# A change to a kernel

A Trainium2 kernel in raw Bass. Each change is traced through the code before it is run; then its result is given, and at the end why.

## The inputs

From the reference program:

~~~python
kernel_name = 'mk_gnn_resnorm_d1_gnn_r32_58c10a'
_drawn_inputs = setup_inputs
def setup_inputs(seed: int=0):
    np.random.seed(seed)
    _w = jnp.asarray
    def _rec_inputs():
        import jax
        import jax.numpy as jnp
        _gk = jax.random.key(seed)
        x = -8.776e-05 + 1 * jax.random.normal(jax.random.fold_in(_gk, 1), (50000, 256), jnp.float32)
        src = jax.random.randint(jax.random.fold_in(_gk, 2), (25000,), 0, 50000, jnp.int32)
        dst = jnp.minimum((50000 * jax.random.uniform(jax.random.fold_in(_gk, 3), (25000,)) ** 2.0).astype(jnp.int32), 49999)
        _o = jnp.argsort(dst, stable=True)
        src = src[_o]
        dst = dst[_o]
        edge_attr_256 = 2.93046e-05 + 1.00006 * jax.random.normal(jax.random.fold_in(_gk, 11), (25000, 256), jnp.float32)
        return (x, src, dst, edge_attr_256)
    x, src, dst, edge_attr_256 = _rec_inputs()
    def _L0_gnn_setup():
        import jax, jax.numpy as jnp
        import numpy as np
        N, E, D = (625, 10000, 256)
        H, C = (8, 32)
        key = jax.random.key(seed)
        ks = jax.random.split(key, 12)
        s = 1.0 / np.sqrt(D)
        return {'x': jax.random.normal(ks[0], (N, D), jnp.float32), 'edge_index': jax.random.randint(ks[1], (2, E), 0, N, jnp.int64), 'edge_attr': jax.random.normal(ks[2], (E, D), jnp.float32), 'Wq': jax.random.normal(ks[3], (D, H * C), jnp.float32) * s, 'bq': jnp.zeros((H * C,), jnp.float32), 'Wk': jax.random.normal(ks[4], (D, H * C), jnp.float32) * s, 'bk': jnp.zeros((H * C,), jnp.float32), 'Wv': jax.random.normal(ks[5], (D, H * C), jnp.float32) * s, 'bv': jnp.zeros((H * C,), jnp.float32), 'We': jax.random.normal(ks[6], (D, H * C), jnp.float32) * s, 'Ws': jax.random.normal(ks[7], (D, H * C), jnp.float32) * s, 'bs': jnp.zeros((H * C,), jnp.float32)}
    _L0_gnn_all = _L0_gnn_setup()
    _L0_gnn_in = {k: v for k, v in _L0_gnn_all.items() if k in ('Wq', 'bq', 'Wk', 'bk', 'Wv', 'bv', 'We', 'Ws', 'bs')}
    del _L0_gnn_all
    return {'x': x, 'src': src, 'dst': dst, 'edge_attr_256': edge_attr_256, 'L0_gnn_Wq': _L0_gnn_in['Wq'], 'L0_gnn_bq': _L0_gnn_in['bq'], 'L0_gnn_Wk': _L0_gnn_in['Wk'], 'L0_gnn_bk': _L0_gnn_in['bk'], 'L0_gnn_Wv': _L0_gnn_in['Wv'], 'L0_gnn_bv': _L0_gnn_in['bv'], 'L0_gnn_We': _L0_gnn_in['We'], 'L0_gnn_Ws': _L0_gnn_in['Ws'], 'L0_gnn_bs': _L0_gnn_in['bs']}
def setup_inputs(seed=0):
    import zlib
    import numpy as np
    out = dict(_drawn_inputs(seed))
    spreads = {'L0_gnn_bq': (0.0, 0.67),
     'L0_gnn_bk': (0.0, 0.8),
     'L0_gnn_bv': (0.0, 0.1),
     'L0_gnn_bs': (0.0, 0.1)}
    factors = {}
    for name, (base, spread) in spreads.items():
        noise = np.random.default_rng([zlib.crc32(name.encode()), seed]).standard_normal(out[name].shape)
        drawn = base * np.exp(spread * noise) if base else spread * noise
        out[name] = jnp.asarray(drawn.astype(out[name].dtype))
    for name, factor in factors.items():
        out[name] = (out[name] * factor).astype(out[name].dtype)
    return out
~~~

## The kernel

This version passes the check below. Parts that the changes do not touch are left out, as marked.

~~~python
from contextlib import ExitStack
import numpy as np
import concourse.bass as bass
from concourse import mybir
P = 128
D = 256
KC = D // P
H = 8
C = D // H
N = 50000
E = 25000
NG = 4
EG = 4
NODE_GROUPS = -(-N // (P * NG))
EDGE_GROUPS = -(-E // (P * EG))
NP = NODE_GROUPS * P * NG
TILES = EDGE_GROUPS * EG
EP = TILES * P
ENTRIES = 2 * TILES
EB = 4
EW = ENTRIES // EB
HC = C + 1
Q = H * HC
DIRECT = 37
NEAR = DIRECT * 2 * EG
TOP_DMAS, ROW_DMAS = 2, 2
SKIP = float(1 << 20)
FAR = 1.5e38
EPS = 1e-5
TINY = 1e-16
# ... lines 31 to 37 stand in the diff
RMV = 3
RZ = 36
LAG = 8
FLAG_STEPS = 7
FRONT = 14
PER_SLOT = 4
SIGNALS = 12
SCATTER_FROM = 48
LATE = 11
SLOTS_FIRST = 7
FLAGS_FROM = 8
MARKS_FROM = 40
BOTH = 60
assert RZ % SIGNALS == 0 and EDGE_GROUPS % FLAG_STEPS == 0 and ENTRIES % EB == 0 and EW <= P
# ... lines 52 to 58 left out
def over(eng, sem, value):
    if value > 0:
        eng.wait_ge(sem, value)
# ... lines 62 to 65 left out
def build(nc, xt, xrows, et, slots, dst_row, flag_rows, cols, edge_ends, entry_cols, entry_row,
# ... lines 67 to 69 left out
    with ExitStack() as ctx:
        def sb(name, shape, dt=F32):
            return ctx.enter_context(nc.sbuf_tensor(name, shape, dt))
        def sem(name):
# ... lines 74 to 80 stand in the diff
        w_kv = [sb(f"w_kv{i}", [P, KC, 2 * D], F32R) for i in range(2)]
        w_q = [sb(f"w_q{i}", [P, KC, Q], F32R) for i in range(2)]
# ... lines 83 to 89 stand in the diff
        where = sb("where", [P, TILES], I32)
        xT = sb("xT", [P, RX, KC, NG, P])
        y = sb("y", [P, RY, NG, D])
# ... lines 93 to 101 left out
        sd = [sb(f"sd{i}", [P, 2 + RD, D], F32R) for i in range(2)]
        kv = sb("kv", [P, RK, 2 * H, HC])
        q = sb("q", [P, RQ, Q])
# ... lines 105 to 108 left out
        z_sb, zout = area[:, RV + RMV:RV + RMV + 2 * EG], area[:, RV + RMV + 2 * EG:]
        prod = sb("prod", [P, Q])
# ... lines 111 to 115 left out
        weight = sb("weight", [EG * H, P])
        upto = sb("upto", [EG * H, P])
        total = [sb(f"total{p}", [EG * H, P]) for p in range(2)]
# ... lines 119 to 126 stand in the diff
        rows_flat = rows_in[:].rearrange("p n i d -> p (n i d)")
        w_raw = rows_flat[:, 0:4 * KC * D].rearrange("p (c i d) -> p c i d", c=KC, i=4)
# ... lines 129 to 140 stand in the diff
        col_i, end_i, inner = marks[:, 0:2].bitcast(I32), marks[:, 2:4].bitcast(I32), marks[:, 4:7]
        ent_i = sb("ent_i", [EW, 3, EB], I32)
        ent_f = sb("ent_f", [EW, EB])
# ... lines 144 to 164 left out
        loaded_f = [sem(f"loaded_f{n}") for n in range(FLAG_STEPS)]
# ... lines 166 to 168 left out
        pool_const = sem("pool_const")
        step = sem("step")
# ... lines 171 to 177 stand in the diff
        biased = sem("biased")
        squared = sem("squared")
# ... lines 180 to 192 left out
        q_mm = sem("q_mm")
        kv_copied = sem("kv_copied")
        q_copied = sem("q_copied")
        v_ready = sem("v_ready")
        prod_ready = sem("prod_ready")
# ... lines 198 to 210 left out
        share_ready = sem("share_ready")
        mv_ready = sem("mv_ready")
        mv_high = sem("mv_high")
# ... lines 214 to 221 stand in the diff
        rows_ready = sem("rows_ready")
        scattered = [sem(f"scattered{r}") for r in range(SIGNALS)]
        tops_out = [sem(f"tops_out{p}") for p in range(2)]
        rows_out = [sem(f"rows_out{p}") for p in range(2)]
# ... lines 226 to 232 left out
        t_summed = sem("t_summed")
        t_var = sem("t_var")
# ... lines 235 to 244 stand in the diff
        bound_rows = bounds.ap().rearrange("(t r) w -> r t w", r=2)
        MARKS = 3 * EDGE_GROUPS
        TAIL = TILES + LAG - 3
        def entry_bank(b):
# ... lines 249 to 270 stand in the diff
            if p >= FRONT:
                n, m = 1 + (p - FRONT - FLAGS_FROM) // 4, (p - FRONT - MARKS_FROM) // 2
                if p % 4 == 0 and 1 <= n < FLAG_STEPS:
                    return [("flags", n)]
                return [("marks", m)] if p % 2 == 0 and 0 <= m < 3 else []
# ... lines 276 to 283 stand in the diff
            sp.dma_start(w_y[:], ws.rearrange("(c k) n -> k c n", k=P)).then_inc(loaded_y, 16)
            sp.dma_start(bias_s[:], bs.partition_broadcast(P)).then_inc(loaded_y, 16)
# ... lines 286 to 290 left out
            def load_rest(n):
# ... lines 292 to 297 left out
                if n == 2:
                    for i, b in enumerate((bk, bv, bq)):
                        sp.dma_start(bias_kvq[:, i * D:(i + 1) * D], b.partition_broadcast(P)).then_inc(loaded_w, 16)
# ... lines 301 to 308 left out
            def load_flags(n):
                span = slice(n * EDGE_GROUPS // FLAG_STEPS * P, (n + 1) * EDGE_GROUPS // FLAG_STEPS * P)
# ... lines 311 to 331 left out
            def load_e(m):
                if m * 2 < TILES:
# ... lines 334 to 348 left out
            def keep_rows(g):
                par = g % 2
                sp.wait_ge(z_copied, (g + 1) * EG)
                for i in range(2):
                    row = z_sb[i * (P - 1):i * (P - 1) + 1, par * EG:(par + 1) * EG, :]
                    if g >= DIRECT:
                        first = g * 2 * EG - (EB - 1) * EW + i
                        to = zrec[first:first + 2 * EG - 1:2, EB - 1, :]
                        sp.dma_start(to, row).then_inc(rows_out[par], 16)
                    else:
                        sp.dma_start(bound_rows[i:i + 1, g * EG:(g + 1) * EG, :], row).then_inc(rows_out[par], 16)
            def load_ends():
                for p in range(2):
                    sp.wait_ge(tops_out[p], 16 * TOP_DMAS * len(range(p, DIRECT + 1, 2)))
                    sp.wait_ge(rows_out[p], 16 * ROW_DMAS * len(range(p, DIRECT, 2)))
# ... lines 364 to 372 left out
            def edge_slot(s):
# ... lines 374 to 377 left out
                if 0 <= s + 1 < FLAG_STEPS - 1:
# ... lines 379 to 389 left out
                g = group_at(s, 7)
                if g is not None:
                    keep_tops(g)
                g = group_at(s, EG + LAG)
                if g is not None:
                    keep_rows(g)
                if s == DIRECT * EG + LAG + 2:
                    load_ends()
                for k in range(PER_SLOT):
                    p = pair_at(s, k)
                    if p is not None:
# ... lines 401 to 403 left out
            for p in range(FRONT):
                node_pair(p)
            for s in edge_slots:
                edge_slot(s)
            for p in range(2):
                sp.wait_ge(tops_out[p], 16 * TOP_DMAS * len(range(p, EDGE_GROUPS, 2)))
                sp.wait_ge(rows_out[p], 16 * ROW_DMAS * len(range(p, EDGE_GROUPS, 2)))
            for r in range(RY):
                sp.wait_ge(stored[r], 16 * len(range(r, NODE_GROUPS, RY)))
            for r in range(SIGNALS):
                sp.wait_ge(scattered[r], 16 * len(range(r, TILES, SIGNALS)))
            sp.wait_ge(t_out, 16 * EB)
        @block.gpsimd
        def _(pool):
            nc.gpsimd.memset(ident[:], 0.0).then_inc(pool_const, 1)
# ... lines 419 to 428 stand in the diff
                    pool.wait_ge(var_ready, u + 1)
                    nc.gpsimd.tensor_tensor(rstd[u % 3][:], var[u % 2][:], half[:], ALU.pow).then_inc(rstd_ready, 1)
            def gather(t):
                if not is_tile(t):
# ... lines 433 to 441 left out
            def root(g):
                pool.wait_ge(vare_ready, g + 1)
                nc.gpsimd.tensor_tensor(rstd2[g % 2][:], vare[:], half[:, 0:EG], ALU.pow).then_inc(rstd2_ready, 1)
            def scatter(t):
# ... lines 446 to 448 left out
                pool.wait_ge(rows_ready, t + 1)
# ... lines 450 to 454 left out
            def edge_slot(s):
                if s == -2:
# ... lines 457 to 463 stand in the diff
                if p is not None:
                    node_pair(p)
# ... lines 466 to 468 left out
                for k in range(3):
                    p = pair_at(s, k)
                    if p is not None:
                        node_pair(p)
            for p in range(FRONT):
                node_pair(p)
            for s in edge_slots:
# ... lines 476 to 485 left out
        def _(act):
            def cast_weights(n):
                parts, at_col, w = raw_weights[n]
                nc.scalar.copy(parts[0][:, :, at_col:at_col + D], w).then_inc(cast, 1)
            def cast_query():
                to = w_q[0][:].rearrange("p c (h e) -> p c h e", e=HC)
# ... lines 492 to 500 stand in the diff
                    return
                over(act, var_ready, u - 1)
                for kind, n in extra(p):
                    if kind == "weights":
                        act.wait_ge(prepped, 1)
# ... lines 506 to 513 stand in the diff
                    nc.scalar.activation(square[j % 2][:], y[:, u % RY, j, :], ACT.Square,
                                         accum_out=ssq[u % 2][:, j:j + 1]).then_inc(squared, 1)
            def high(t):
                if not is_tile(t):
# ... lines 518 to 520 left out
                over(act, z_mm, t - RD + 1)
                src, dst = t % 2, 2 + t % RD
                nc.scalar.copy(sd[0][:, src:dst + 1:dst - src, :],
                               turn_b[:].rearrange("p (i d) -> p i d", i=2)).then_inc(high_ready, 1)
            def high_e(m):
                if m * 2 >= TILES:
# ... lines 527 to 529 left out
                nc.scalar.copy(e_part[0][m % 2][:].rearrange("p j c e -> p (j c e)"), eT[m % 2][:]).then_inc(e_high, 1)
            def copy_kv(t):
                if not is_tile(t):
                    return
                act.wait_ge(kv_mm, t + 1)
# ... lines 535 to 546 stand in the diff
                act.wait_ge(below_ready, g + 1)
                over(act, weight_turned, g)
                nc.scalar.activation(weight[:], below[:], ACT.Exp, scale=SCALE).then_inc(weight_ready, 1)
            def high_mv(t):
                if not is_tile(t):
                    return
# ... lines 553 to 567 stand in the diff
                g, j = divmod(t, EG)
                act.wait_ge(offset_ready, g + 1)
                if t >= RZ:
                    act.wait_ge(scattered[t % SIGNALS], ((t - RZ) // SIGNALS + 1) * 16)
                nc.scalar.activation(zout[:, t % RZ, :], z_sb[:, t % (2 * EG), :], ACT.Identity,
# ... lines 573 to 579 stand in the diff
                    weigh(g)
                for at_slot, k in ((s - 1, 3), (s, 0)):
# ... lines 582 to 592 stand in the diff
                if s == TAIL + 2:
                    act.wait_ge(t_below, 1)
                    nc.scalar.activation(erun, epk, ACT.Exp, scale=SCALE).then_inc(t_p, 1)
                if pair_at(s, 2) is not None:
                    node_pair(pair_at(s, 2))
# ... lines 598 to 604 stand in the diff
        def _(dve):
            made = [0]
            def then(ins):
                made[0] += 1
# ... lines 609 to 615 stand in the diff
            then(nc.vector.tensor_reduce(mean[:, 0:KC], w_y[:], AX.X, ALU.add))
            then(nc.vector.tensor_reduce(mean[:, KC:], bias_s[:], AX.X, ALU.add))
            then(nc.vector.tensor_scalar(mean[:], mean[:], 1.0 / D, None, ALU.mult))
            for c in range(KC):
                then(nc.vector.tensor_scalar(w_y[:, c], w_y[:, c], mean[:, c:c + 1], None, ALU.subtract))
# ... lines 621 to 627 stand in the diff
                    nc.vector.tensor_copy(by_head[:, :, 0:C], heads(bias_kvq[:, 2 * D:]))
                if n == 1:
                    nc.vector.tensor_tensor(w_tmp.rearrange("p (c d) -> p c d", c=KC), w_raw[:, :, 2, :],
                                            bias_kvq[:, 0:D].unsqueeze(1).to_broadcast([P, KC, D]), ALU.mult)
                    then(nc.vector.tensor_tensor(b_tmp, bias_kvq[:, 2 * D:], bias_kvq[:, 0:D], ALU.mult))
# ... lines 633 to 639 stand in the diff
                hi, lo = (a[:, :, at_col:at_col + D] for a in parts)
                dve.wait_ge(cast, n + 1)
                nc.vector.tensor_tensor(lo, w, hi.bitcast(F32), ALU.subtract)
            def split_query():
                hi, lo = (a[:].rearrange("p c (h e) -> p c h e", e=HC) for a in w_q)
                dve.wait_ge(cast, CAST_QUERY)
                for c in range(KC):
                    nc.vector.tensor_tensor(lo[:, c, :, 0:C], heads(w_raw[:, c, 2, :]),
# ... lines 648 to 662 stand in the diff
                    nc.vector.tensor_tensor(inner[:, 0, :], col_i[:, 0, :], col_i[:, 1, :], ALU.is_equal)
                if n == 1:
                    nc.vector.tensor_tensor(inner[:, 1, :], col_i[:, 0, :], end_i[:, 0, :], ALU.is_equal)
                    then(nc.vector.tensor_tensor(inner[:, 2, :], col_i[:, 0, :], end_i[:, 1, :], ALU.is_equal))
                if n == 2:
                    then(nc.vector.tensor_tensor(inner[:, 0, :], inner[:, 0, :], inner[:, 1, :], ALU.max))
                    then(nc.vector.tensor_tensor(inner[:, 0, :], inner[:, 0, :], inner[:, 2, :], ALU.max))
                    then(nc.vector.scalar_tensor_tensor(out=where[:], in0=inner[:, 0, :], scalar=SKIP, in1=col_f[:],
                                                        op0=ALU.mult, op1=ALU.add))
            def flag_starts(n):
                dve.wait_ge(loaded_f[n], 16 * EG)
                groups = slice(n * EDGE_GROUPS // FLAG_STEPS, (n + 1) * EDGE_GROUPS // FLAG_STEPS)
                nc.vector.memset(at[:, groups, 0:1], -FAR)
                nc.vector.memset(at[:, groups, P:], -FAR)
                then(nc.vector.tensor_tensor(at[:, groups, 1:P], target[:, groups, 1:], target[:, groups, 0:P - 1],
                                             ALU.not_equal))
                then(nc.vector.tensor_scalar(at[:, groups, 1:P], at[:, groups, 1:P], -FAR, None, ALU.mult))
            def columns(n):
                dve.wait_ge(loaded_i, 16)
                then(nc.vector.tensor_copy(col_f[:], col_i[:, 0, :]))
# ... lines 683 to 689 stand in the diff
                    over(dve, stored[u % RY], u // RY * 16)
                dve.wait_ge(node_mm, p + 1)
                nc.vector.tensor_tensor(
                    y[:, u % RY, 2 * b:2 * b + 2, :],
                    node_bank(p)[:].rearrange("p (j d) -> p j d", j=2),
                    bias_s[:].unsqueeze(1).to_broadcast([P, 2, D]), ALU.add).then_inc(biased, 1)
            def variance(u):
                dve.wait_ge(squared, (u + 1) * NG)
                over(dve, rstd_ready, u - 1)
                nc.vector.tensor_scalar(var[u % 2][:], ssq[u % 2][:], 1.0 / D, EPS, ALU.mult,
                                        ALU.add).then_inc(var_ready, 1)
            def scale(u):
                dve.wait_ge(rstd_ready, u + 1)
                for j in range(NG):
                    ins = nc.vector.tensor_scalar(y[:, u % RY, j, :], y[:, u % RY, j, :], rstd[u % 3][:, j:j + 1],
                                                  None, ALU.mult)
                ins.then_inc(node_rows, 1)
            def node_pair(p):
                u, b = divmod(p, 2)
                if u < NODE_GROUPS:
                    add_bias(p)
                for kind, n in extra(p):
                    works[kind](n)
                if b == 0 and 1 <= u <= NODE_GROUPS:
                    variance(u - 1)
                if b == 1 and 2 <= u < NODE_GROUPS + 2:
                    scale(u - 2)
            def low(t):
                if not is_tile(t):
                    return
                dve.wait_ge(high_ready, t + 1)
                src, dst = t % 2, 2 + t % RD
                hi, lo = (a[:, src:dst + 1:dst - src, :] for a in sd)
                nc.vector.tensor_tensor(lo, turn_b[:].rearrange("p (i d) -> p i d", i=2), hi.bitcast(F32),
                                        ALU.subtract).then_inc(low_ready, 1)
            def low_e(m):
                if m * 2 >= TILES:
                    return
                dve.wait_ge(e_high, m + 1)
                nc.vector.tensor_tensor(e_part[1][m % 2][:].rearrange("p j c e -> p (j c e)"), eT[m % 2][:],
                                        e_part[0][m % 2][:].rearrange("p j c e -> p (j c e)").bitcast(F32),
                                        ALU.subtract).then_inc(e_low, 1)
            def values(t):
                if is_tile(t):
                    dve.wait_ge(kv_copied, t + 1)
                    over(dve, mv_ready, t - RV + 1)
                    nc.vector.tensor_tensor(heads(v[:, t % RV, :]), kv[:, t % RK, 0:H, 0:C], kv[:, t % RK, H:, 0:C],
                                            ALU.add).then_inc(v_ready, 1)
            def products(t):
                if is_tile(t):
                    dve.wait_ge(q_copied, t + 1)
                    over(dve, alpha_ready, t)
                    nc.vector.tensor_tensor(prod[:].rearrange("p (h e) -> p h e", e=HC), kv[:, t % RK, 0:H, :],
                                            q[:, t % RQ, :].rearrange("p (h e) -> p h e", e=HC),
                                            ALU.mult).then_inc(prod_ready, 1)
            def scores(t):
                if is_tile(t):
                    g, j = divmod(t, EG)
                    dve.wait_ge(prod_ready, t + 1)
                    if j == 0:
                        over(dve, alpha_turned, g - 1)
                    nc.vector.tensor_reduce(alpha[g % 2][:, j:EG * H:EG],
                                            prod[:].rearrange("p (h e) -> p h e", e=HC), AX.X,
                                            ALU.add).then_inc(alpha_ready, 1)
            def compare(t):
                if is_tile(t):
                    g, j = divmod(t, EG)
                    dve.wait_ge(dst_in[g % 2], (g // 2 + 1) * 16)
                    over(dve, z_mm, t - RSAME + 1)
                    nc.vector.tensor_scalar(same[:, t % RSAME, :], dst_all[g % 2][:, j * P:(j + 1) * P],
                                            col_f[:, t:t + 1], None, ALU.is_equal).then_inc(same_ready, 1)
            def maximum_before(g):
                dve.wait_ge(alpha_turned, g + 1)
                over(dve, peak_ready, g)
                nc.vector.tensor_tensor_scan(run[:], at[:, g, 0:P], aT_ps, -FAR, ALU.add, ALU.max).then_inc(run_ready, 1)
            def maximum_after(g):
# ... lines 766 to 768 left out
                nc.vector.tensor_tensor_scan(peak[g % 2][:, ::-1], at[:, g, 1:P + 1][:, ::-1], run[:, ::-1], -FAR,
                                             ALU.add, ALU.max).then_inc(peak_ready, 1)
            def shift(g):
                dve.wait_ge(peak_ready, g + 1)
                over(dve, weight_ready, g)
                nc.vector.tensor_tensor(below[:], aT_ps, peak[g % 2][:], ALU.subtract).then_inc(below_ready, 1)
            def sum_before(g):
# ... lines 776 to 778 left out
                nc.vector.tensor_tensor_scan(upto[:], keep[:], weight[:], 0.0, ALU.mult, ALU.add).then_inc(upto_ready, 1)
            def sum_after(g):
# ... lines 781 to 783 left out
                nc.vector.tensor_tensor_scan(total[g % 2][:, ::-1], at[:, g, 1:P + 1][:, ::-1], upto[:, ::-1], -FAR,
                                             ALU.add, ALU.max).then_inc(total_ready, 1)
            def keep_den(g):
                dve.wait_ge(weight_turned, g + 1)
                over(dve, rden_ready, g)
                nc.vector.tensor_scalar(den[:], total_ps, TINY, None, ALU.add).then_inc(den_kept, 1)
# ... lines 790 to 793 left out
            def share_out(g):
                dve.wait_ge(rden_ready, g + 1)
                over(dve, mv_ready, g * EG)
                nc.vector.tensor_tensor(share[:], weight_ps, rden[:], ALU.mult).then_inc(share_ready, 1)
            def messages(t):
                if is_tile(t):
                    g, j = divmod(t, EG)
# ... lines 801 to 804 left out
                    nc.vector.tensor_tensor(heads(mv[:, t % RMV, :]), heads(v[:, t % RV, :]),
                                            wide(share[:, j:EG * H:EG], C), ALU.mult).then_inc(mv_ready, 1)
            def low_mv(t):
                if is_tile(t):
                    dve.wait_ge(mv_high, t + 1)
# ... lines 810 to 834 stand in the diff
            def t_then(ins):
                t_made[0] += 1
                ins.then_inc(t_step, 1)
                dve.wait_ge(t_step, t_made[0])
            def mark_entries():
# ... lines 840 to 850 left out
                t_then(nc.vector.tensor_scalar(eflag[:, 1:ENTRIES], eflag[:, 1:ENTRIES], -FAR, None, ALU.mult))
# ... lines 852 to 854 left out
                t_then(nc.vector.scalar_tensor_tensor(out=egoto[:], in0=enext[:], scalar=SKIP, in1=ent_f[:],
                                                      op0=ALU.mult, op1=ALU.add))
                for i in range(EB):
                    ins = nc.vector.tensor_scalar(esame[i], erow_i[0:EW, :], ent_f[:, i:i + 1], None, ALU.is_equal)
                t_then(ins)
            def entry_step(n):
                if n == 0:
# ... lines 862 to 864 left out
                    t_then(nc.vector.tensor_tensor_scan(erun, eflag[:, 0:ENTRIES], epk, -FAR, ALU.add, ALU.max))
                if n == 1:
                    t_then(nc.vector.tensor_tensor_scan(epeak[:, ::-1], eflag[:, 1:][:, ::-1], erun[:, ::-1], -FAR,
                                                        ALU.add, ALU.max))
                    nc.vector.tensor_tensor(epk, epk, epeak, ALU.subtract).then_inc(t_below, 1)
                    t_then(nc.vector.tensor_tensor(etot, etot, ekeep, ALU.mult))
                if n == 2:
                    dve.wait_ge(t_p, 1)
                    t_then(nc.vector.tensor_tensor(etot, etot, erun, ALU.mult))
                    t_then(nc.vector.tensor_tensor_scan(eupto, egoes, etot, 0.0, ALU.mult, ALU.add))
                if n == 3:
# ... lines 876 to 890 stand in the diff
                if scan is not None:
                    maximum_after(scan)
                if sums is not None:
                    sum_after(sums)
                if den_g is not None:
                    invert(den_g)
                if norm is not None:
                    variance_of(norm)
                products(s - 1)
                if scan is not None:
                    shift(scan)
                if den_g is not None:
                    share_out(den_g)
# ... lines 904 to 906 left out
                if pair_at(s, 0) is not None:
                    node_pair(pair_at(s, 0))
# ... lines 909 to 917 stand in the diff
                    mark_entries()
                if 0 <= s - TAIL < 4:
                    entry_step(s - TAIL)
                for k in (1, 2):
                    if pair_at(s, k) is not None:
                        node_pair(pair_at(s, k))
            for p in range(FRONT):
                node_pair(p)
            for s in edge_slots:
                edge_slot(s)
            dve.wait_ge(t_turned, 1)
            t_then(nc.vector.tensor_scalar(eden[:], small_b[0:EW, EB * H:2 * EB * H], TINY, None, ALU.add))
            t_then(nc.vector.reciprocal(erden[:], eden[:]))
            t_then(nc.vector.tensor_tensor(eshare[:], small_b[0:EW, 0:EB * H], erden[:], ALU.mult))
            for b in range(EB):
                if b == EB - 1:
                    for p in range(2):
                        dve.wait_ge(rows_out[p], 16 * ROW_DMAS * len(range(p, EDGE_GROUPS, 2)))
                nc.vector.tensor_tensor(heads(emv[:, b, :]), heads(zrec[:, b, :]),
                                        wide(eshare[:, b * H:(b + 1) * H], C), ALU.mult).then_inc(t_mv, 1)
            for b in range(EB):
                dve.wait_ge(t_summed, b + 1)
                ins = nc.vector.bn_stats(estats[:, b, :], entry_bank(b))
            t_then(ins)
            for b in range(EB):
                ins = nc.vector.bn_aggr(emoments[:, b, :], estats[:, b, :])
            t_then(ins)
            nc.vector.tensor_scalar(evar[:], emoments[:, :, 1], EPS, None, ALU.add).then_inc(t_var, 1)
            dve.wait_ge(t_rstd, 1)
            for b in range(EB):
                ins = nc.vector.tensor_scalar(ez[:, b, :], entry_bank(b), emoments[:, b, 0:1], erstd[:, b:b + 1],
                                              ALU.subtract, ALU.mult)
                ins.then_inc(t_rows, 1)
        @block.tensor
        def _(pe):
            pe.wait_ge(consts, 1)
            def node_pair(p):
                u, b = divmod(p, 2)
# ... lines 956 to 958 left out
                over(pe, biased, p - 3 if p < FRONT else p - 1)
                for i in range(2):
                    for c in range(KC):
                        ins = nc.tensor.matmul(node_bank(p)[:, i * D:(i + 1) * D],
                                               xT[:, u % RX, c, 2 * b + i, :], w_y[:, c, :],
                                               start=(c == 0), stop=(c == KC - 1))
                ins.then_inc(node_mm, 1)
            def turn(t):
                if not is_tile(t):
# ... lines 968 to 970 left out
                for i in range(2):
                    for c in range(KC):
                        ins = nc.tensor.transpose(turn_b[:, (i * KC + c) * P:(i * KC + c + 1) * P],
                                                  rows_in[:, t % RIN, i, c * P:(c + 1) * P], ident[:])
                ins.then_inc(turned, 1)
            def product(to, rows, weights, first, last):
                terms = [(c, a, b) for c in range(KC) for a, b in ((0, 0), (0, 1), (1, 0))]
                for n, (c, a, b) in enumerate(terms):
                    ins = nc.tensor.matmul(to, rows[a][:, c * P:(c + 1) * P], weights[b][:, c, :],
                                           start=(first and n == 0), stop=(last and n == len(terms) - 1))
                return ins
            def aggregate(t):
                if not is_tile(t):
# ... lines 984 to 990 stand in the diff
                nc.tensor.matmul(z_bank(t), same[:, t % RSAME, :], mv_part[1][:, t % 2, :], start=False,
                                 stop=True).then_inc(z_mm, 1)
            def project_kv(t):
                if not is_tile(t):
# ... lines 995 to 997 left out
                product(kv_b[t % 2][:], [a[:, t % 2, :] for a in sd], w_kv, True, False)
                pe.wait_ge(e_low, t // 2 + 1)
                product(kv_b[t % 2][:, 0:D], [a[t // 2 % 2][:, t % 2].rearrange("p c e -> p (c e)") for a in e_part],
                        w_e, False, True).then_inc(kv_mm, 1)
# ... lines 1002 to 1010 stand in the diff
                nc.tensor.transpose(aT_ps, alpha[g % 2][:], ident[:]).then_inc(alpha_turned, 1)
            def turn_weights(g):
# ... lines 1013 to 1015 left out
                nc.tensor.transpose(weight_ps, weight[:], ident[0:EG * H, 0:EG * H])
                nc.tensor.transpose(total_ps, total[g % 2][:], ident[0:EG * H, 0:EG * H]).then_inc(weight_turned, 1)
            def edge_slot(s):
                def pair(place):
                    if pair_at(s, place) is not None:
# ... lines 1021 to 1023 left out
                aggregate(s - LAG)
# ... lines 1025 to 1028 left out
                for work, first in ((turn_alpha, 4), (turn_weights, 6)):
                    g = group_at(s, first)
                    if g is not None:
                        work(g)
# ... lines 1033 to 1041 stand in the diff
            for i, kept in enumerate((etot, epeak)):
                for b in range(EB):
                    ins = nc.tensor.transpose(small_b[0:EW, (i * EB + b) * H:(i * EB + b + 1) * H],
                                              kept[:, b * EW:(b + 1) * EW], ident[0:H, 0:H])
            ins.then_inc(t_turned, 1)
            pe.wait_ge(q_copied, TILES)
            pe.wait_ge(kv_copied, TILES)
            pe.wait_ge(low_ready, TILES)
            for i in range(EB):
                pe.wait_ge(t_mv, i + 1)
                for b in range(EB):
                    ins = nc.tensor.matmul(entry_bank(b), esame[i][:, b * EW:(b + 1) * EW],
                                           emv[:, i, :], start=(i == 0), stop=(i == EB - 1))
                    if i == EB - 1:
                        ins.then_inc(t_summed, 1)
    return nc
def kernel(x, src, dst, edge_attr_256, L0_gnn_Wq, L0_gnn_bq, L0_gnn_Wk, L0_gnn_bk, L0_gnn_Wv, L0_gnn_bv,
# ... lines 1059 to 1070 left out
    tiles = dp.reshape(TILES, P)
    nxt = np.concatenate([dp[1:], dp[-1:]]).reshape(TILES, P)
    entry = tiles[:, [0, P - 1]]
    other = np.stack([np.full(TILES, -1, dst.dtype), tiles[:, 0]], 1)
# ... lines 1075 to 1093 left out
    args = [nc.dram_tensor(f"{name}_dram", a.shape, mybir.dt.from_np(a.dtype), kind="ExternalInput").ap()
# ... lines 1095 to 1099 left out
~~~

## The check

Each version is built for the chip and then run in the instruction-level simulator with its race detector on. The run must end, and the outputs must be finite and agree with the reference within bounds. A version can fail by a data race, a semaphore race, a deadlock, NaN or inf, wrong values, a read of memory that it has not written, or a refusal by the build. The simulator fills memory that was never written with NaN and refuses most reads of bytes that still belong to an earlier tile.

## Change 1, to the kernel above

~~~diff
--- before.py
+++ after.py
@@ -31,7 +31,7 @@
 SCALE = float(C) ** -0.5
 RX, RY = 3, 5
 RIN = 6
-RQ, RK = 2, 2
+RQ, RK = 1, 2
 RD = 10
 RSAME = 10
 RV = 8
@@ -74,7 +74,6 @@
             return ctx.enter_context(nc.semaphore(name))
         bank = [ctx.enter_context(nc.psum_tensor(f"bank{i}", [P, 512], F32)) for i in range(8)]
         ident = sb("ident", [P, P])
-        ones = sb("ones", [P, P], BF16)
         half = sb("half", [P, NG])
         w_y = sb("w_y", [P, KC, D])
         w_s = [sb(f"w_s{i}", [P, KC, D], F32R) for i in range(2)]
@@ -83,7 +82,8 @@
         w_e = [sb(f"w_e{i}", [P, KC, D], F32R) for i in range(2)]
         aug = sb("aug", [P, KC * H])
         bias_s = sb("bias_s", [P, D])
-        bias3 = sb("bias3", [P, Q + D], BF16)
+        bias_q = sb("bias_q", [P, Q])
+        bias_z = sb("bias_z", [P, D])
         mean = sb("mean", [P, KC + 1])
         at = sb("at", [EG * H, EDGE_GROUPS, P + 1], BF16)
         col_f = sb("col_f", [P, TILES])
@@ -119,8 +119,8 @@
         den = sb("den", [P, EG * H])
         rden = sb("rden", [P, EG * H])
         share = sb("share", [P, EG * H])
-        stats = sb("stats", [P, 2 * EG, 6])
-        moments = [sb(f"moments{p}", [P, EG, 2]) for p in range(2)]
+        z_sum = sb("z_sum", [P, 2 * EG])
+        z_ssq = sb("z_ssq", [P, 2 * EG])
         vare = sb("vare", [P, EG])
         rstd2 = [sb(f"rstd2{p}", [P, EG]) for p in range(2)]
         offset = [sb(f"offset{p}", [P, EG]) for p in range(2)]
@@ -129,12 +129,11 @@
         spare = rows_flat[:, 4 * KC * D:]
         w_tmp = spare[:, 0:KC * D]
         b_tmp = spare[:, KC * D:KC * D + D]
-        part = [spare[:, i * (Q + D) // 2:(i + 1) * (Q + D) // 2].bitcast(BF16) for i in range(2)]
         flat = area[:].rearrange("p n d -> p (n d)")
         late = flat[:, (RV + RMV + 2 * EG + LATE) * D:]
         target_row = late[0:EG * H, 0:EDGE_GROUPS * P].bitcast(I32)
         target = target_row.rearrange("p (g e) -> p g e", e=P)
-        bias_kvq, bias_all = flat[:, 0:3 * D], flat[:, 3 * D:4 * D + Q]
+        bias_kvq = flat[:, 0:3 * D]
         early = flat[:, (RV + RMV + 2 * EG) * D:]
         marks = early[:, 0:7 * TILES].rearrange("p (n t) -> p n t", t=TILES)
         assert 7 * TILES <= LATE * D
@@ -171,7 +170,6 @@
         consts = sem("consts")
         prepped = sem("prepped")
         cast = sem("cast")
-        left = sem("left")
         prepared = sem("prepared")
         x_in = [sem(f"x_in{r}") for r in range(RX)]
         node_mm = sem("node_mm")
@@ -214,8 +212,7 @@
         mv_low = sem("mv_low")
         z_mm = sem("z_mm")
         z_copied = sem("z_copied")
-        stats_ready = sem("stats_ready")
-        moments_ready = sem("moments_ready")
+        z_squared = sem("z_squared")
         vare_ready = sem("vare_ready")
         rstd2_ready = sem("rstd2_ready")
         offset_ready = sem("offset_ready")
@@ -235,10 +232,11 @@
         t_rstd = sem("t_rstd")
         t_rows = sem("t_rows")
         t_out = sem("t_out")
-        turn_b, kv_b, q_b, small_b = bank[0], bank[1:3], bank[3], bank[5]
+        turn_b, kv_b, small_b = bank[0], bank[1:3], bank[5]
         aT_ps = small_b[0:EG * H, 0:P]
         weight_ps = small_b[:, P:P + EG * H]
         total_ps = small_b[:, P + EG * H:P + 2 * EG * H]
+        square_ps = small_b[:, 2 * P:2 * P + D]
         def node_bank(p):
             return bank[(6, 7, 4, 5)[p % 4]] if p < FRONT else bank[6 + p % 2]
         out_groups = out.rearrange("(g p j) d -> g p j d", p=P, j=NG)
@@ -249,22 +247,24 @@
             return (bank[0], bank[1], bank[2], bank[3])[b][0:EW, 0:D]
         def z_bank(t):
             return bank[4 + t % 2 * 2 if t >= BOTH else 4][:, 0:D]
+        def q_bank(t):
+            return bank[3 + t % 2 * 4 if t >= BOTH else 3][:, 0:Q]
         def is_tile(t):
             return 0 <= t < TILES
         def group_at(s, first):
             g, left_over = divmod(s - first, EG)
             return g if left_over == 0 and 0 <= g < EDGE_GROUPS else None
-        edge_slots = range(-2, TILES + LAG + 10)
+        edge_slots = range(-2, TILES + LAG + 11)
         PAIR_STEPS = 2 * NODE_GROUPS + 6
         def pair_at(s, place):
             p = FRONT + (s + 2) * PER_SLOT + place
             return p if s >= -2 and p < PAIR_STEPS else None
         def scattered_by(s):
-            return max(0, min(s - LAG - 6, (s - SCATTER_FROM + 1) * 5 // 4, TILES))
+            return max(0, min(s - LAG - 7, (s - SCATTER_FROM + 1) * 5 // 4, TILES))
         raw_weights = ((w_s, 0, w_y[:]), (w_kv, 0, w_raw[:, :, 0]), (w_kv, D, w_raw[:, :, 1]),
                        (w_e, 0, w_raw[:, :, 3]))
         extras = ([("prep", n) for n in range(3)] + [("weights", n) for n in range(len(raw_weights))] +
-                  [("query", 0)] + [("biases", n) for n in range(3)] + [("flags", 0), ("columns", 0), ("done", 0)])
+                  [("query", 0), ("done", 0), ("flags", 0), ("columns", 0)])
         CAST_QUERY = len(raw_weights) + 1
         EXTRAS_FROM = 7
         def extra(p):
@@ -276,8 +276,8 @@
             k = (p - EXTRAS_FROM) * 2
             return extras[k:k + 2] if k >= 0 else []
         assert EXTRAS_FROM + len(extras) / 2 <= FRONT
-        assert (MARKS_FROM + 6) / PER_SLOT < LAG + 6
-        assert FLAGS_FROM == 2 * PER_SLOT and FLAG_STEPS < LAG + 6 + LATE
+        assert (MARKS_FROM + 6) / PER_SLOT < LAG + 7
+        assert FLAGS_FROM == 2 * PER_SLOT and FLAG_STEPS < LAG + 7 + LATE
         block = ctx.enter_context(nc.Block())
         @block.sync
         def _(sp):
@@ -419,10 +419,9 @@
             pool.wait_ge(pool_const, 1)
             nc.gpsimd.affine_select(out=ident[:], in_=ident[:], compare_op=ALU.not_equal, fill=1.0, base=0,
                                     pattern=[[-1, P]], channel_multiplier=1).then_inc(pool_const, 1)
-            nc.gpsimd.memset(ones[:], 1.0).then_inc(pool_const, 1)
             nc.gpsimd.memset(half[:], -0.5).then_inc(pool_const, 1)
             nc.gpsimd.memset(kv[:, :, 0:H, C:], 1.0).then_inc(pool_const, 1)
-            pool.wait_ge(pool_const, 5)
+            pool.wait_ge(pool_const, 4)
             def node_pair(p):
                 u = p // 2 - 1
                 if p % 2 == 0 and 0 <= u < NODE_GROUPS:
@@ -457,7 +456,7 @@
                     pool.wait_ge(prepared, 1)
                     for t in range(RIN - 2):
                         gather(t)
-                g = group_at(s, LAG + EG)
+                g = group_at(s, LAG + EG + 1)
                 if g is not None:
                     root(g)
                 p = pair_at(s - 1, 3)
@@ -492,9 +491,6 @@
                 for c in range(KC):
                     nc.scalar.copy(to[:, c, :, 0:C], heads(w_raw[:, c, 2, :]))
                 nc.scalar.copy(to[:, :, :, C], aug[:].rearrange("p (c h) -> p c h", c=KC)).then_inc(cast, 1)
-            def cast_biases(i):
-                over(act, left, i)
-                nc.scalar.copy(part[i % 2], bias_all).then_inc(cast, 1)
             def node_pair(p):
                 u, b = divmod(p, 2)
                 if u >= NODE_GROUPS:
@@ -506,8 +502,6 @@
                         cast_weights(n)
                     if kind == "query":
                         cast_query()
-                    if kind == "biases":
-                        cast_biases(n)
                 act.wait_ge(biased, p + 1)
                 for j in (2 * b, 2 * b + 1):
                     over(act, squared, u * NG + j - 1)
@@ -535,12 +529,6 @@
                 over(act, prod_ready, t - RK + 1)
                 nc.scalar.copy(kv[:, t % RK, :, 0:C],
                                kv_b[t % 2][:].rearrange("p (h c) -> p h c", c=C)).then_inc(kv_copied, 1)
-            def copy_q(t):
-                if not is_tile(t):
-                    return
-                act.wait_ge(q_mm, t + 1)
-                over(act, prod_ready, t - RQ + 1)
-                nc.scalar.copy(q[:, t % RQ, :], q_b[:, 0:Q]).then_inc(q_copied, 1)
             def weigh(g):
                 over(act, upto_ready, g)
                 nc.scalar.activation(keep[:], at[:, g, 0:P], ACT.Exp).then_inc(keep_ready, 1)
@@ -553,15 +541,15 @@
                 act.wait_ge(mv_ready, t + 1)
                 over(act, z_mm, t - 1)
                 nc.scalar.copy(mv_part[0][:, t % 2, :], mv[:, t % RMV, :]).then_inc(mv_high, 1)
-            def copy_z(t):
+            def square_z(t):
                 if not is_tile(t):
                     return
-                g, j = divmod(t, EG)
-                act.wait_ge(z_mm, t + 1)
-                over(act, rows_ready, t - 2 * EG + 1)
-                if j == 0:
-                    over(act, rows_out[g % 2], g // 2 * 16 * ROW_DMAS)
-                nc.scalar.copy(z_sb[:, t % (2 * EG), :], z_bank(t)).then_inc(z_copied, 1)
+                act.wait_ge(z_copied, t + 1)
+                over(act, z_squared, t)
+                over(act, vare_ready, t // EG - 1)
+                at_col = slice(t % (2 * EG), t % (2 * EG) + 1)
+                nc.scalar.activation(square_ps, z_sb[:, t % (2 * EG), :], ACT.Square, bias=z_sum[:, at_col],
+                                     scale=-float(D), accum_out=z_ssq[:, at_col]).then_inc(z_squared, 1)
             def normalise(t):
                 if not is_tile(t):
                     return
@@ -573,7 +561,6 @@
                                      bias=offset[g % 2][:, j:j + 1],
                                      scale=rstd2[g % 2][:, j:j + 1]).then_inc(rows_ready, 1)
             def edge_slot(s):
-                copy_q(s - 1)
                 high(s + 1)
                 g = group_at(s, 5)
                 if g is not None:
@@ -582,11 +569,11 @@
                     p = pair_at(at_slot, k)
                     if p is not None:
                         node_pair(p)
-                copy_z(s - LAG)
+                square_z(s - LAG - 1)
                 if s % 2 == 0:
                     high_e(s // 2 + 1)
                 high_mv(s - 7)
-                normalise(s - LAG - 6)
+                normalise(s - LAG - 7)
                 if pair_at(s, 1) is not None:
                     node_pair(pair_at(s, 1))
                 copy_kv(s)
@@ -598,7 +585,6 @@
             act.wait_ge(consts, 1)
             for p in range(FRONT):
                 node_pair(p)
-            act.wait_ge(prepared, 1)
             for s in edge_slots:
                 edge_slot(s)
         @block.vector
@@ -609,7 +595,7 @@
                 ins.then_inc(step, 1)
                 dve.wait_ge(step, made[0])
             dve.wait_ge(loaded_y, 16 * 2)
-            dve.wait_ge(pool_const, 5)
+            dve.wait_ge(pool_const, 4)
             for c in range(KC):
                 diag = w_y[:, c, c * P:(c + 1) * P]
                 then(nc.vector.tensor_tensor(diag, diag, ident[:], ALU.add))
@@ -621,7 +607,7 @@
             then(nc.vector.tensor_scalar(bias_s[:], bias_s[:], mean[:, KC:], None, ALU.subtract))
             nc.vector.engine_nop().then_inc(consts, 1)
             def prepare(n):
-                by_head = bias_all[:, 0:Q].rearrange("p (h e) -> p h e", e=HC)
+                by_head = bias_q[:].rearrange("p (h e) -> p h e", e=HC)
                 if n == 0:
                     dve.wait_ge(loaded_w, 16 * 7)
                     then(nc.vector.tensor_tensor(w_raw[:, :, 1, :], w_raw[:, :, 1, :], w_raw[:, :, 0, :], ALU.subtract))
@@ -633,7 +619,7 @@
                 if n == 2:
                     nc.vector.tensor_reduce(aug[:], w_tmp.rearrange("p (h c) -> p h c", c=C), AX.X, ALU.add)
                     nc.vector.tensor_reduce(by_head[:, :, C], heads(b_tmp), AX.X, ALU.add)
-                    then(nc.vector.tensor_tensor(bias_all[:, Q:], bias_s[:], bias_kvq[:, D:2 * D], ALU.add))
+                    then(nc.vector.tensor_tensor(bias_z[:], bias_s[:], bias_kvq[:, D:2 * D], ALU.add))
                     nc.vector.engine_nop().then_inc(prepped, 1)
             def split_weights(n):
                 parts, at_col, w = raw_weights[n]
@@ -648,15 +634,6 @@
                                             hi[:, c, :, 0:C].bitcast(F32), ALU.subtract)
                 nc.vector.tensor_tensor(lo[:, :, :, C], aug[:].rearrange("p (c h) -> p c h", c=KC),
                                         hi[:, :, :, C].bitcast(F32), ALU.subtract)
-            def split_biases(i):
-                dve.wait_ge(cast, CAST_QUERY + i + 1)
-                if i < 2:
-                    nc.vector.tensor_tensor(bias_all, bias_all, part[i % 2], ALU.subtract).then_inc(left, 1)
-                if i == 0:
-                    then(nc.vector.tensor_scalar(bias3[:], part[0], ident[:, 0:1], None, ALU.mult))
-                else:
-                    then(nc.vector.scalar_tensor_tensor(out=bias3[:], in0=part[i % 2], scalar=ident[:, i:i + 1],
-                                                        in1=bias3[:], op0=ALU.mult, op1=ALU.add))
             def mark_segments(n):
                 if n == 0:
                     dve.wait_ge(loaded_m, 16 * 3)
@@ -683,7 +660,7 @@
             def done(n):
                 nc.vector.engine_nop().then_inc(prepared, 1)
             works = {"prep": prepare, "weights": split_weights, "query": lambda n: split_query(),
-                     "biases": split_biases, "marks": mark_segments, "flags": flag_starts, "columns": columns, "done": done}
+                     "marks": mark_segments, "flags": flag_starts, "columns": columns, "done": done}
             def add_bias(p):
                 u, b = divmod(p, 2)
                 if b == 0:
@@ -810,25 +787,32 @@
                     over(dve, z_mm, t - 1)
                     nc.vector.tensor_tensor(mv_part[1][:, t % 2, :], mv[:, t % RMV, :],
                                             mv_part[0][:, t % 2, :].bitcast(F32), ALU.subtract).then_inc(mv_low, 1)
-            def spread(t):
+            def take_q(t):
                 if is_tile(t):
-                    dve.wait_ge(z_copied, t + 1)
-                    over(dve, moments_ready, t // EG - 1)
-                    nc.vector.bn_stats(stats[:, t % (2 * EG), :], z_sb[:, t % (2 * EG), :]).then_inc(stats_ready, 1)
-            def moments_of(g):
-                dve.wait_ge(stats_ready, (g + 1) * EG)
-                over(dve, offset_ready, g - 1)
-                for j in range(EG):
-                    ins = nc.vector.bn_aggr(moments[g % 2][:, j, :], stats[:, g % 2 * EG + j, :])
-                ins.then_inc(moments_ready, 1)
+                    dve.wait_ge(q_mm, t + 1)
+                    over(dve, prod_ready, t - RQ + 1)
+                    nc.vector.tensor_tensor(q[:, t % RQ, :], q_bank(t), bias_q[:], ALU.add).then_inc(q_copied, 1)
+            def take_z(t):
+                if is_tile(t):
+                    g, j = divmod(t, EG)
+                    dve.wait_ge(z_mm, t + 1)
+                    over(dve, rows_ready, t - 2 * EG + 1)
+                    if j == 0:
+                        over(dve, rows_out[g % 2], g // 2 * 16 * ROW_DMAS)
+                    at_col = slice(t % (2 * EG), t % (2 * EG) + 1)
+                    nc.vector.scalar_tensor_tensor(out=z_sb[:, t % (2 * EG), :], in0=z_bank(t), scalar=0.0, in1=bias_z[:],
+                                                   op0=ALU.add, op1=ALU.add,
+                                                   accum_out=z_sum[:, at_col]).then_inc(z_copied, 1)
             def variance_of(g):
-                dve.wait_ge(moments_ready, g + 1)
+                dve.wait_ge(z_squared, (g + 1) * EG)
                 over(dve, rstd2_ready, g)
-                nc.vector.tensor_scalar(vare[:], moments[g % 2][:, :, 1], EPS, None, ALU.add).then_inc(vare_ready, 1)
+                at_cols = slice(g % 2 * EG, (g % 2 + 1) * EG)
+                nc.vector.tensor_scalar(vare[:], z_ssq[:, at_cols], 1.0 / D ** 3, EPS, ALU.mult,
+                                        ALU.add).then_inc(vare_ready, 1)
             def offsets(g):
                 dve.wait_ge(rstd2_ready, g + 1)
                 over(dve, rows_ready, (g - 1) * EG)
-                nc.vector.scalar_tensor_tensor(out=offset[g % 2][:], in0=moments[g % 2][:, :, 0], scalar=-1.0,
+                nc.vector.scalar_tensor_tensor(out=offset[g % 2][:], in0=z_sum[:, g % 2 * EG:(g % 2 + 1) * EG], scalar=-1.0 / D,
                                                in1=rstd2[g % 2][:], op0=ALU.mult,
                                                op1=ALU.mult).then_inc(offset_ready, 1)
             t_made = [0]
@@ -876,15 +860,14 @@
                     nc.vector.tensor_tensor_scan(epeak[:, ::-1], eflag[:, 1:][:, ::-1], eupto[:, ::-1], -FAR,
                                                  ALU.add, ALU.max).then_inc(t_total, 1)
             def edge_slot(s):
-                scan, sums, den_g, norm = (group_at(s, k) for k in (5, 6, 7, LAG + 4))
+                scan, sums, den_g, norm = (group_at(s, k) for k in (5, 6, 7, LAG + 5))
+                take_q(s - 1)
                 if scan is not None:
                     maximum_before(scan)
                 if sums is not None:
                     sum_before(sums)
                 if den_g is not None:
                     keep_den(den_g)
-                if norm is not None:
-                    moments_of(norm)
                 values(s - 1)
                 if pair_at(s - 1, 3) is not None:
                     node_pair(pair_at(s - 1, 3))
@@ -909,9 +892,9 @@
                 compare(s)
                 if s % 2:
                     low_e((s + 1) // 2)
-                spread(s - LAG)
+                take_z(s - LAG)
                 low_mv(s - 7)
-                offset_g = group_at(s, LAG + 5)
+                offset_g = group_at(s, LAG + 6)
                 if offset_g is not None:
                     offsets(offset_g)
                 if s == MARKS:
@@ -984,7 +967,6 @@
                     return
                 over(pe, z_copied, t - 1 if t > BOTH else t)
                 product(z_bank(t), [a[:, 2 + t % RD, :] for a in sd], w_s, True, False)
-                nc.tensor.matmul(z_bank(t), ones[:], bias3[:, Q:], start=False, stop=False)
                 pe.wait_ge(same_ready, t + 1)
                 pe.wait_ge(mv_low, t + 1)
                 nc.tensor.matmul(z_bank(t), same[:, t % RSAME, :], mv_part[0][:, t % 2, :], start=False, stop=False)
@@ -1002,9 +984,8 @@
             def project_q(t):
                 if not is_tile(t):
                     return
-                over(pe, q_copied, t)
-                nc.tensor.matmul(q_b[:, 0:Q], ones[:], bias3[:, 0:Q], start=True, stop=False)
-                product(q_b[:, 0:Q], [a[:, 2 + t % RD, :] for a in sd], w_q, False, True).then_inc(q_mm, 1)
+                over(pe, q_copied, t - 1 if t > BOTH else t)
+                product(q_bank(t), [a[:, 2 + t % RD, :] for a in sd], w_q, True, True).then_inc(q_mm, 1)
             def turn_alpha(g):
                 pe.wait_ge(alpha_ready, (g + 1) * EG)
                 over(pe, share_ready, g)
@@ -1033,9 +1014,10 @@
                 pair(3)
             for p in range(FRONT):
                 node_pair(p)
-            pe.wait_ge(biased, FRONT)
-            pe.wait_ge(prepared, 1)
             for s in edge_slots:
+                if s == 0:
+                    pe.wait_ge(biased, FRONT)
+                    pe.wait_ge(prepared, 1)
                 edge_slot(s)
             pe.wait_ge(t_total, 1)
             pe.wait_ge(share_ready, EDGE_GROUPS)
~~~

### Trace

1. Hunks in order.
- RQ 2→1: `q` has one slot.
- `ones`, `bias3`, `part`, `bias_all`, `left`, `cast_biases`, `split_biases` removed; `bias_q` [P,Q] and `bias_z` [P,D] added.
- `stats`, `moments` replaced by `z_sum`, `z_ssq` [P,8]; new semaphore `z_squared`.
- `q_b` replaced by `q_bank(t)`: bank 3, or bank 7 for odd t ≥ 60. `square_ps` is bank 5, columns 256:512.
- `edge_slots` one longer; `scattered_by`, `root`, `normalise`, `norm`, `offset_g` one slot later.
- `extras` shortened, "done" moved before "flags".
- `pool_const` 5→4.
- ACT loses `copy_q`, `copy_z` and the `prepared` wait, and gains `square_z`.
- DVE gains `take_q`, `take_z`; `variance_of` and `offsets` rewritten.
- PE loses both bias matmuls; the `project_q` wait changes; the `biased` and `prepared` waits move to s == 0.

2. Constants. NODE_GROUPS = 98, EDGE_GROUPS = 49, TILES = 196, PAIR_STEPS = 202, Q = 264. `pair_at` gives p = 14 + 4(s+2) + place < 202, so pairs end at s = 44.

3. `pool_const`: `ident` memset, `affine_select`, `half`, `kv` memset give 4 increments, matching both waits.

4. `extras` has 3+4+4 = 11 entries; 7 + 5.5 ≤ 14 holds. p = 10 runs weights 3 and query; p = 11 runs done and flags 0; p = 12 runs columns. `prepared` now fires before `columns`. `col_f` is read by `compare` and `mark_segments` on DVE, after the `then(...)` self-wait in `columns`. `prepared` guards the gathers into `rows_in`, where `w_raw`, `w_tmp` and `b_tmp` live. Their last DVE readers are in `split_query`, before the `engine_nop`, and ACT's reads are covered by `dve.wait_ge(cast, CAST_QUERY)`. The bodies of `gather` and `load_flags` are left out.

5. `bias_q` is written in `prepare(0)` (columns 0:C per head) and `prepare(2)` (column C), which covers all 264 columns. `bias_z` is written in `prepare(2)` under `then`. Both precede `take_q(0)`. The `bias_kvq` bytes in `area` are last read in `prepare(2)`, before `prepped`, which ACT waits on at p = 8, so the dropped ACT `prepared` wait leaves these bytes covered.

6. RQ = 1. `take_q(t)` waits `prod_ready ≥ t`, so `products(t-1)` is complete; `products(t)` waits `q_copied ≥ t+1`. In DVE slot s, `take_q(s-1)` precedes `products(s-1)`, and `products(s-2)` ran a slot earlier. The slot is safe both ways.

7. `q_bank`. t = 59 uses bank 3 with wait 59. t = 60 uses bank 3 with wait 60, so `take_q(59)` is done. t = 61 uses bank 7 with wait 60; its earlier users were node pairs, last p = 195, whose `add_bias` precedes `take_q(59)` on DVE by many slots. t = 62 uses bank 3 with wait 61, covering `take_q(60)`. t = 195 uses bank 7 with wait 194, covering tile 193. `start=True` on the first term resets the bank's bits. The tail's `q_copied ≥ 196` is met.

8. The moved PE waits. Slots −2 and −1 run node pairs p = 14 to 21 in banks 6/7 under `over(pe, biased, p-1)`, and `turn` in bank 0, which needs only gathered rows and `ident`. The edge work first uses banks 4 and 5 and the split weights at s ≥ 0, behind the waits.

9. `take_z(t)` waits `z_mm ≥ t+1` and `rows_ready ≥ t-7`. In scalar_tensor_tensor one tensor input is in PSUM and one in SBUF, which is allowed. Does the overwrite of `z_sb[t%8]` and `z_sum[t%8]` race earlier readers? `normalise(t-8)` follows `offset_ready`, `rstd2_ready`, `vare_ready` and `z_squared ≥ (g+1)·4`, so `square_z(t-8)` is complete; `offsets` of that group is complete through `offset_ready`. Deadlock test: `take_z(t)` is in DVE slot t+8 and `normalise(t-8)` in ACT slot t+7. For t = 8, `normalise(0)` in slot 15 needs `offsets(0)` in DVE slot 14, `root(0)` in slot 13, `variance_of(0)` in slot 13, and `square_z(3)` in ACT slot 12, which needs `take_z(3)` in slot 11. Every need points backwards.

10. Arithmetic. The activation computes (−D·z + Σz)², and its sum is D²·Σ(z−mean)² = D³·var, so `1.0 / D ** 3` gives the variance. `offsets` gives −mean·rstd. `bias_z` replaces the `ones`×`bias3` term, and `keep_rows` sees the same values. `z_ssq[t%8]` is overwritten only after `vare_ready ≥ t//4 − 1`, which covers group g−2.

11. `square_ps` lies in bank 5 on all 128 partitions, beside `aT_ps` (columns 0:128, partitions 0:32), `weight_ps` and `total_ps` (128:192). The Trainium skill, "PSUM — Partial Sum Buffer", states that two engines on one bank and quadrant at once raise a collision even at disjoint columns, and that guarding must go by bank and not by address. Are ACT's writes ordered against the other users of bank 5?
- `square_z(t)` waits only on `z_copied ≥ t+1`, `z_squared ≥ t` and `vare_ready`.
- `square_z(0)` is in ACT slot 9, released by `take_z(0)` near the end of DVE slot 8.
- DVE slot 9 has scan = `group_at(9,5)` = 1: `maximum_before(1)` and `shift(1)` read `aT_ps` in bank 5, quadrant 0. Their waits are `alpha_turned`, `peak_ready` and `weight_ready`; none names `z_squared`.
- `maximum_before(1)` comes after `take_z(0)` on DVE, so `z_copied` does not cover it. ACT's `weigh(1)` precedes `square_z(0)` and waits `below_ready ≥ 2`, so for slot 9 both DVE reads are complete first. This slot closes.

12. The following slots. `square_z(1)` is in ACT slot 10. PE slot 10 runs `turn_weights(1)` (`group_at(10,6)` = 1), writing bank 5 over 128 partitions. Its waits are in lines left out, but those lines are unchanged and `z_squared` is new, so they cannot name it. `square_z(0)` follows `weigh(1)` on ACT: `weight_ready` fires, then ACT goes on towards `square_z(0)`. No printed wait places `square_z(0)` or `square_z(1)` before or after that write. `square_z(1)` needs `take_z(1)` from DVE slot 9, which precedes `total_ready` for group 1 in slot 10 and carries no knowledge of the transpose.

13. DVE slot 11 has `keep_den(1)` reading `total_ps` and `share_out(1)` reading `weight_ps`, waiting on `weight_turned`, `rden_ready` and `mv_ready`. ACT slot 11 has `square_z(2)`, released by `take_z(2)` in DVE slot 10, just before those reads. Nothing orders them: DVE's first wait on `z_squared` is `variance_of(0)` in slot 13, and ACT's later wait on `mv_ready` comes after `square_z`. An ACT write and DVE reads of bank 5 are unordered. The same holds at slot 4g+7 for every group up to 48, and `turn_alpha`, waiting on `alpha_ready` and `share_ready`, is likewise unordered with the squares.

14. Space: `bias_q` and `bias_z` add 2080 bytes per partition; `ones`, `bias3` and one `q` slot free 256 + 1040 + 1056. The total shrinks.

15. Weighing. Counts, slots, banks 3 and 7 and the arithmetic close. The open fault is the ACT write to `square_ps` in bank 5, unordered with PE transposes and DVE reads of the same bank and quadrants in every group from slot 9 onward. The bytes are disjoint, so the failure rests on the bank rule and not on an address overlap. The forecast is a PSUM bank conflict, first met around slots 9 to 11.

Verdict before the run: it fails with a data race (chance of passing: 36 in 100).

### Result

The version failed with a data race.

~~~text
PsumBankConflict: PSUM bank conflict (core 0): PE WRITE(bank5) and the earlier Activation WRITE(bank5) both use PSUM bank 5, partitions 0-31, and nothing orders them: the earlier instruction is Activation instruction #170 and engine PE is only synchronized with Activation instructions through #165.
Prior Instruction I-4304 : ACT Activation wait:S[z_squared]>=1 out=[dt.float32@bank5_set+256:[[512, 128], [1, 256]], dt.float32@z_ssq_set+1:[[8, 128], [1, 1]]] in=[dt.float32@area_set+3072:[[14080, 128], [1, 256]], dt.float32@z_sum_set+1:[[8, 128], [1, 1]], -256, 0] func=ActivationFunctionType.Square  update:S[z_squared]++1
Current Instruction I-17818 :  PE Matmult wait:S[share_ready]>=1 out=[dt.float32@bank5_set+128:[[512, 128], [1, 32]]] in=[dt.float32@ident_set:[[128, 32], [1, 32]], dt.float32@weight_set:[[128, 32], [1, 128]]] start_tensor_calc=True stop_tensor_calc=True is_transpose=True tile_size=(32, 128) tile_position=(0, 0) 
~~~

## Trying a fix

Step 12 found it: Activation #170, with `z_squared` >= 1, is `square_z(1)` writing `square_ps`; I-17818 is the `weight_ps` transpose of `turn_weights(1)`, ordered only through #165. The squares are scratch, so SBUF's `square` can take them, given both directions of ACT self-waits.

~~~diff
--- before.py
+++ after.py
@@ -237,5 +237,4 @@
         weight_ps = small_b[:, P:P + EG * H]
         total_ps = small_b[:, P + EG * H:P + 2 * EG * H]
-        square_ps = small_b[:, 2 * P:2 * P + D]
         def node_bank(p):
             return bank[(6, 7, 4, 5)[p % 4]] if p < FRONT else bank[6 + p % 2]
@@ -504,4 +503,5 @@
                         cast_query()
                 act.wait_ge(biased, p + 1)
+                over(act, z_squared, (p - FRONT - 1) // PER_SLOT - 2 - LAG)
                 for j in (2 * b, 2 * b + 1):
                     over(act, squared, u * NG + j - 1)
@@ -547,7 +547,8 @@
                 act.wait_ge(z_copied, t + 1)
                 over(act, z_squared, t)
+                act.wait_ge(squared, 2 * min(FRONT + (t + LAG + 3) * PER_SLOT + 1, 2 * NODE_GROUPS))
                 over(act, vare_ready, t // EG - 1)
                 at_col = slice(t % (2 * EG), t % (2 * EG) + 1)
-                nc.scalar.activation(square_ps, z_sb[:, t % (2 * EG), :], ACT.Square, bias=z_sum[:, at_col],
+                nc.scalar.activation(square[t % 2][:], z_sb[:, t % (2 * EG), :], ACT.Square, bias=z_sum[:, at_col],
                                      scale=-float(D), accum_out=z_ssq[:, at_col]).then_inc(z_squared, 1)
             def normalise(t):
~~~

ACT no longer touches bank 5, which closes every pairing there. The new waits name only increments already issued on ACT: 118 of `squared` before `square_z(0)`, 392 at the end, so they cannot deadlock. No space is added. The risks are the left-out declaration of `square`, which some tail buffer may share, and a later fault that this stop hid. Both look less likely than a pass. Chance of passing: 82 in 100.

The patched version passed the check.

The run confirms that ACT's squares can leave bank 5 for the node squares' scratch; it was not run on a chip. The patch cures the fault and keeps the change. It orders more than the reuse needs: each `square_z` waits for all issued node squares, in either buffer, though only `square[t % 2]` is reused. The self-waits were not tested alone. That the node squares' scratch was free for this use rested on the left-out declaration of `square`. No printed ACT instruction still touches bank 5.

## Why change 1 failed

The Trainium skill, "PSUM — Partial Sum Buffer", gives the rule: two engines must be kept apart by bank × quadrant, even at disjoint columns. Before the change no printed ACT instruction touched bank 5, and semaphores such as `share_ready` and `weight_turned` ordered PE and DVE there. A chip would be harmed when the two accesses overlap: the same page reports a collision error, status 1004, for a TensorE write against a ScalarE write at disjoint columns (measured on one host).

The trace in hindsight. Step 12 decided it, on the bank rule of step 11.

Step 12 is false in part: "No printed wait places `square_z(0)` or `square_z(1)` before or after that write." For `square_z(0)` a printed chain exists: `high_mv(2)` follows it in ACT slot 9, `low_mv(2)` waits `mv_high ≥ 3`, and `aggregate(2)` waits `mv_low ≥ 3` ahead of `turn_weights(1)`.

Step 13 is false in part: "Nothing orders them" does not hold in slot 11. Before `square_z(2)`, ACT runs `node_pair(pair_at(11, 0))`, p = 66, which waits `biased ≥ 67`, and DVE issues that `add_bias` after `keep_den(1)` and `share_out(1)`. The same chain orders slot 4g+7 up to slot 43 (g = 9, p = 194), so "every group up to 48" is false, and so is step 15's "in every group" as far as the DVE reads go.

The message does not show the conflicts with DVE reads in later groups or with `turn_alpha`; any such conflict shares the cause and is absent from the patched version. Steps 4, 8 and 12 rested partly on left-out lines; the message confirms step 12's gap for `square_z(1)`. The patched version's pass in the simulator supports steps 3 to 10.

To carry over. When a change puts an engine's scratch output into free columns of a PSUM bank, list every other engine's access to that bank and quadrant and find a wait, or a chain of waits through other engines, that orders each pair; disjoint columns do not separate them.
